# A change to a kernel

A Trainium2 kernel in Tile for eight cores. Each change is traced through the code before it is run; then its result is given, and at the end why.

## The inputs

From the reference program:

~~~python
kernel_name = 'mk_xattn_ffn_d1_seqx_r4_c7e211'
~~~

The reference program's inputs, by name, type and shape, before any split over the cores:

~~~text
x: bfloat16 [4, 512, 1024]
ctx_4096: bfloat16 [4, 64, 1024]
L0_xattn_Wq: bfloat16 [1536, 1024]
L0_xattn_Wk: bfloat16 [384, 1024]
L0_xattn_Wv: bfloat16 [384, 1024]
L0_xattn_Wo: bfloat16 [1024, 1536]
L0_ffn_w_gate: bfloat16 [2752, 1024]
L0_ffn_w_up: bfloat16 [2752, 1024]
L0_ffn_w_down: bfloat16 [1024, 2752]
~~~

## The kernel

This version passes the check below.

~~~python
from contextlib import ExitStack
from concourse import mybir, bass
from concourse.masks import make_identity
from concourse.libnrt import PhysicalAddress, get_dma_mask_from_physical, logical_to_physical_core_id
BF = mybir.dt.bfloat16
F32 = mybir.dt.float32
I8 = mybir.dt.int8
ALU = mybir.AluOpType
AF = mybir.ActivationFunctionType
X = mybir.AxisListType.X
POOL = mybir.EngineType.Pool
SCALE = 96.0 ** -0.5
GROUPS = [list(range(8))]
def input_shard_spec():
    eight = ("core_a", "core_b", "hbm")
    return {
        "x": (("core_a", "core_b"), None, None),
        "ctx_4096": (("core_a", "core_b"), None, None),
        "L0_xattn_Wq": ("hbm", None),
        "L0_xattn_Wk": ("hbm", None),
        "L0_xattn_Wv": ("hbm", None),
        "L0_xattn_Wo": (eight, None),
        "L0_ffn_w_gate": (eight, None),
        "L0_ffn_w_up": (eight, None),
        "L0_ffn_w_down": (eight, None),
    }
def kernel(tc, ins, outs):
    nc = tc.nc
    out = outs[0]
    x, ctx = ins["x"], ins["ctx_4096"]
    Wq, Wk, Wv, Wo = (ins["L0_xattn_" + n] for n in ("Wq", "Wk", "Wv", "Wo"))
    Wg, Wu, Wd = (ins["L0_ffn_w_" + n] for n in ("gate", "up", "down"))
    V, S, G, T = nc.vector, nc.scalar, nc.gpsimd, nc.tensor
    es = ExitStack()
    P0 = es.enter_context(tc.sbuf_pool(name="p0", bufs=1))
    idt = P0.tile([128, 128], BF, name="idt")
    make_identity(nc, idt[:])
    half = P0.tile([128, 1], F32, name="half")
    G.memset(half[:], -0.5)
    gu_all = [P0.tile([128, 8, 8, 344], BF, name="gu_all%d" % i) for i in range(2)]
    x1 = [P0.tile([128, 1024], F32, name="x1_%d" % c) for c in range(2)]
    xqT = [P0.tile([128, 8, 128], BF, name="xqT%d" % c) for c in range(2)]
    sx = [P0.tile([128, 1], F32, name="sx%d" % c) for c in range(2)]
    wsend = [P0.tile([128, 2752], BF, name="ws%d" % i) for i in range(2)]
    dsend = P0.tile([128, 22, 128], BF, name="dsend")
    def ln_stats(pool, src):
        st = pool.tile([128, 12], F32, name="bnst", bufs=3)
        mv = pool.tile([128, 4], F32, name="bnmv", bufs=4)
        V.bn_stats(st[:, 0:6], src[:, 0:512])
        V.bn_stats(st[:, 6:12], src[:, 512:1024])
        V.bn_aggr(mv[:, 0:2], st[:])
        V.tensor_scalar(mv[:, 2:3], mv[:, 1:2], 1e-5, None, ALU.add)
        G.tensor_tensor(mv[:, 3:4], mv[:, 2:3], half[:], ALU.pow)
        return mv
    def ln_norm(mv, src, dst):
        V.tensor_scalar(dst, src, mv[:, 0:1], mv[:, 3:4], ALU.subtract, ALU.mult)
    def absmax_scale(pool, am, s):
        n = s.shape[0]
        inv = pool.tile([128, 1], F32, name="inv", bufs=4)
        V.tensor_scalar(s, am, 1.0 / 127.0, 1e-8, ALU.mult, ALU.max)
        V.reciprocal(inv[0:n, :], s)
        return inv[0:n, :]
    def copy(eng, dst, src):
        if eng == "s":
            S.copy(dst, src)
        else:
            V.tensor_copy(dst, src)
    ae = ExitStack()
    A = ae.enter_context(tc.sbuf_pool(name="att", bufs=1))
    wo_all = A.tile([128, 8, 12, 128], BF, name="wo_all")
    aorecv = [A.tile([128, 1536], BF, name="aorecv%d" % c) for c in range(2)]
    wosend = A.tile([128, 12, 128], BF, name="wosend")
    qT = A.tile([128, 8, 512], BF, name="qT")
    kT = A.tile([128, 2, 576], BF, name="kT")
    v = A.tile([128, 4, 2, 98], BF, name="v")
    vc = A.tile([128, 2, 2, 98], BF, name="vc")
    xo = A.tile([128, 2, 1024], BF, name="xo")
    ee = ExitStack()
    e2 = ExitStack()
    E2 = e2.enter_context(tc.sbuf_pool(name="early2", bufs=1, side="right"))
    L1 = e2.enter_context(tc.sbuf_pool(name="loop", bufs=1, side="right"))
    E = ee.enter_context(tc.sbuf_pool(name="early", bufs=1, side="right"))
    aos = L1.tile([128, 3072], BF, name="aos")
    aosend = [aos[:, q * 768:(q + 1) * 768] for q in range(4)]
    ring = L1.tile([128, 18, 128], BF, name="ring")
    def blk(i, b, n=1):
        p = 2 + b if i % 2 == 0 else (11 + b if b < 7 else b - 7)
        return ring[:, p:p + n, :]
    pe1 = ExitStack()
    PE1 = pe1.enter_context(tc.psum_pool(name="ps1", bufs=1))
    pid = nc.sync.partition_id()
    G.memset(vc[:], 0.0)
    G.memset(vc[0:64, 0, :, 96:97], 1.0)
    G.memset(vc[64:128, 1, :, 96:97], 1.0)
    G.memset(v[:, :, :, 96:97], 1.0)
    G.memset(dsend[:, 21, :], 0.0)
    scratch = gu_all[1][:].rearrange("p r k o -> p (r k o)")
    def slot(i):
        return scratch[:, i * 1024:(i + 1) * 1024]
    def load(a, *parts):
        for (r0, n, w, src) in parts:
            nc.sync.dma_start(out=a[r0:r0 + n, 0:w], in_=src)
        return a
    def bank():
        return PE1.tile([128, 512], F32, name="bk", bufs=8)
    def transpose_blocks(mk, src, rows, dst, ncol=8, evict="s"):
        t = mk()[:].bitcast(BF).rearrange("p (k r) -> p k r", k=8)
        for k in range(ncol):
            T.transpose(t[:, k, 0:rows], src[0:rows, k * 128:(k + 1) * 128], idt[0:rows, 0:rows])
        copy(evict, dst, t[:, 0:ncol, 0:rows])
    xnT = E.tile([128, 8, 640], BF, name="xnT")
    wkT = aos[:, 0:1536].rearrange("p (k r) -> p k r", k=8)
    wvT = aos[:, 1536:3072].rearrange("p (k r) -> p k r", k=8)
    xt, wkv, wq = {}, {}, {}
    def load_x(t):
        xt[t] = load(slot(t), (0, 128, 1024, x[0, t * 128:(t + 1) * 128, :]))
    def load_kv(i, g):
        wkv[2 * i + g] = load(slot(5 + 2 * i + g), (0, 96, 1024, (Wk, Wv)[i][g * 96:(g + 1) * 96, :]))
    def load_q(i):
        g, j = i // 3, i % 3
        r0 = (4 * g + 3) * 96 + 32 * j
        wq[i] = load(slot(9 + i), (0, 96, 1024, Wq[(4 * g + j) * 96:(4 * g + j + 1) * 96, :]), (96, 32, 1024, Wq[r0:r0 + 32, :]))
    gu_nat = [[scratch[:, 16896 + t * 1024:17920 + t * 1024] for t in range(3)],
              [scratch[:, 19968:20992]] + [ring[:, 9 * t:9 * t + 8, :].rearrange("p b t -> p (b t)") for t in range(2)]]
    dn_nat = E2.tile([128, 2752], BF, name="dn")
    wo_nat = scratch[:, 15360:16896]
    def load_gu(wi, t):
        load(gu_nat[wi][t], (0, 128 if t < 2 else 88, 1024, (Wg, Wu)[wi][t * 128:min(344, t * 128 + 128), :]))
    load_x(0)
    load_kv(0, 0)
    load_x(1)
    load_kv(0, 1)
    load_x(2)
    load_q(0)
    load_x(3)
    cx = load(slot(4), (0, 64, 1024, ctx[0]), (64, 64, 1024, ctx[0]))
    load_q(1)
    load_kv(1, 0)
    load_kv(1, 1)
    load_gu(0, 0)
    load_gu(0, 1)
    load_gu(0, 2)
    load_q(2)
    load_gu(1, 0)
    load_q(3)
    load_gu(1, 1)
    load_gu(1, 2)
    load_q(4)
    load_q(5)
    load(dn_nat, (0, 128, 2752, Wd[:, :]))
    load(wo_nat, (0, 128, 1536, Wo[:, :]))
    for c in range(2):
        nc.sync.dma_start(out=xo[:, c, :], in_=x[0, bass.ds((pid % 2) * 128 + c * 256, 128), :])
    def x_trans(t):
        transpose_blocks(bank, xt[t], 128, xnT[:, :, t * 128:(t + 1) * 128], evict="sssv"[t])
    def prep_kv(i, wT, ev):
        for g in range(2):
            transpose_blocks(bank, wkv[2 * i + g], 96, wT[:, :, g * 96:(g + 1) * 96], evict=ev)
    wqT = {}
    wq_store = [xqT[0][:], xqT[1][:], x1[0][:].bitcast(BF)[:, 0:1024].rearrange("p (k r) -> p k r", k=8),
                x1[1][:].bitcast(BF)[:, 0:1024].rearrange("p (k r) -> p k r", k=8)]
    def wq_trans(i):
        wqT[i] = wq_store[i % 4]
        transpose_blocks(bank, wq[i], 128, wqT[i], evict="s")
    qps = {}
    def q_proj(i, mk=None, ks=(0, 8)):
        g, j = i // 3, i % 3
        if ks[0] == 0:
            qps[i] = (mk or bank)()
        ps = qps[i]
        for k in range(*ks):
            T.matmul(ps[:], lhsT=wqT[i][:, k, :], rhs=xnT[:, k, 0:512], start=k == 0, stop=k == 7)
        if ks[1] < 8:
            return
        S.activation(qT[0:96, 4 * g + j, :], ps[0:96, :], AF.Copy, scale=SCALE)
        if i == 3:
            S.activation(qT[32 * j:32 * j + 32, 4 * g + 3, :], ps[96:128, :], AF.Copy, scale=SCALE)
        else:
            V.tensor_scalar(qT[32 * j:32 * j + 32, 4 * g + 3, :], ps[96:128, :], SCALE, None, ALU.mult)
    psc = []
    def k_proj(g):
        if g == 0:
            psc.append(bank())
        ps = bank()
        lt = [wkT[:, k, g * 96:g * 96 + 96] for k in range(8)]
        for k in range(8):
            T.matmul(ps[0:96, :], lhsT=lt[k], rhs=xnT[:, k, 0:512], start=k == 0, stop=k == 7)
        for k in range(8):
            T.matmul(psc[0][0:96, g * 64:g * 64 + 64], lhsT=lt[k], rhs=xnT[:, k, 512:576], start=k == 0, stop=k == 7)
        V.tensor_copy(kT[0:96, g, 0:512], ps[0:96, :])
        if g == 1:
            V.tensor_copy(kT[0:96, :, 512:576], psc[0][0:96, 0:128].rearrange("p (g n) -> p g n", g=2))
    def v_proj(t):
        ps = bank()
        for k in range(8):
            T.matmul(ps[:, 0:192], lhsT=xnT[:, k, t * 128:(t + 1) * 128], rhs=wvT[:, k, :], start=k == 0, stop=k == 7)
        pv = ps[:, 0:192].rearrange("p (g d) -> p g d", g=2)
        if t < 4:
            S.copy(v[:, t, :, 0:96], pv)
        else:
            S.copy(vc[0:64, 0, :, 0:96], pv[0:64])
            S.copy(vc[64:128, 1, :, 0:96], pv[64:128])
    def scales(a, rows, widths):
        am = E.tile([128, 4], F32, name="wam", bufs=4)
        for i, (t, w) in enumerate(zip(a, widths)):
            V.tensor_reduce(out=am[0:rows, i:i + 1], in_=t[0:rows, 0:w], axis=X, op=ALU.max, apply_absolute_value=True)
        if len(a) > 1:
            V.tensor_reduce(out=am[0:rows, 3:4], in_=am[0:rows, 0:len(a)], axis=X, op=ALU.max)
        m = am[0:rows, 3:4] if len(a) > 1 else am[0:rows, 0:1]
        s = am[0:rows, 3:4]
        return s, absmax_scale(E, m, s)
    def requant(a, rows, n, s, inv, eng, qeng=None):
        i8 = E2.tile([128, 1024], I8, name="wi8", bufs=2)
        if qeng is None:
            S.activation(i8[0:rows, 0:n], a[0:rows, 0:n], AF.Copy, scale=inv)
        else:
            qeng.tensor_scalar(i8[0:rows, 0:n], a[0:rows, 0:n], inv, None, ALU.mult)
        dq = E2.tile([128, 1024], BF, name="wdq", bufs=4)
        eng.tensor_scalar(dq[0:rows, 0:n], i8[0:rows, 0:n], s, None, ALU.mult)
        return dq
    dqs = {}
    def quant_gu(wi, t):
        rows = 128 if t < 2 else 88
        a = gu_nat[wi][t]
        s, inv = scales([a], rows, [1024])
        dqs[wi, t] = requant(a, rows, 1024, s, inv, (G, V)[wi])
    def trans_gu(wi, t, mk=None):
        rows = 128 if t < 2 else 88
        snd = wsend[wi][:].rearrange("p (k r) -> p k r", k=8)
        transpose_blocks(mk or bank, dqs[wi, t], rows, snd[:, :, t * 128:t * 128 + rows], evict="sv"[t % 2])
    def trans_wo():
        transpose_blocks(bank, wo_nat[:, 0:1024], 128, wosend[:, 0:8, :], evict="v")
        transpose_blocks(bank, wo_nat[:, 1024:1536], 128, wosend[:, 8:12, :], ncol=4)
    dn = [dn_nat[:, c0:c0 + w] for (c0, w) in ((0, 1024), (1024, 1024), (2048, 704))]
    dns = []
    def scales_dn():
        dns.extend(scales(dn, 128, (1024, 1024, 704)))
    def quant_dn(i):
        w = dn[i].shape[1]
        dqs["d", i] = requant(dn[i], 128, w, dns[0], dns[1], G, G)
    def trans_dn(i):
        dq = dqs["d", i]
        t = mps[1][:].bitcast(BF).rearrange("p (k r) -> p k r", k=8)
        nb = dn[i].shape[1] // 128
        for k in range(nb):
            T.transpose(t[:, k, :], dq[:, k * 128:(k + 1) * 128], idt[:])
        if i == 2:
            T.transpose(t[0:64, nb, :], dq[:, 640:704], idt[:])
        copy("sv"[i % 2], dsend[:, 8 * i:8 * i + nb, :], t[:, 0:nb, :])
        if i == 2:
            S.copy(dsend[0:64, 21, :], t[0:64, nb, :])
    PE_, DVE_, ACT_ = mybir.EngineType.PE, mybir.EngineType.DVE, mybir.EngineType.Activation
    with tc.manual_schedule(engines={PE_, DVE_, POOL}):
        mv = [None] * 4
        mv[0] = ln_stats(E, xt[0])
        mv[1] = ln_stats(E, xt[1])
        prep_kv(0, wkT, "s")
        ln_norm(mv[0], xt[0], xt[0])
        x_trans(0)
        wq_trans(0)
        mv[2] = ln_stats(E, xt[2])
        ln_norm(mv[1], xt[1], xt[1])
        x_trans(1)
        mv[3] = ln_stats(E, xt[3])
        ln_norm(mv[2], xt[2], xt[2])
        transpose_blocks(bank, cx, 128, xnT[:, :, 512:640], evict="v")
        x_trans(2)
        ln_norm(mv[3], xt[3], xt[3])
        x_trans(3)
    region = tc.manual_schedule(engines={PE_, POOL})
    region.__enter__()
    quant_gu(0, 0)
    wq_trans(1)
    k_proj(0)
    quant_gu(0, 1)
    prep_kv(1, wvT, "s")
    k_proj(1)
    quant_gu(0, 2)
    wq_trans(2)
    q_proj(0)
    quant_gu(1, 0)
    wq_trans(3)
    v_proj(0)
    v_proj(1)
    trans_gu(0, 0)
    q_proj(1)
    quant_gu(1, 1)
    trans_gu(0, 1)
    wq_trans(4)
    v_proj(2)
    v_proj(3)
    quant_gu(1, 2)
    q_proj(2)
    trans_gu(0, 2)
    wq_trans(5)
    scales_dn()
    v_proj(4)
    trans_wo()
    trans_gu(1, 0)
    cc_cm = tc.collective(
        replica_groups=GROUPS,
        shared_outs=[wo_all[:], gu_all[0][:], gu_all[1][:], aorecv[0][:], aorecv[1][:]], sems=5)
    cc = cc_cm.__enter__()
    i_wo = cc.remote_dma_broadcast_einops(
        wo_all[:].rearrange("p r k o -> p r (k o)"), wosend[:].rearrange("p k o -> p (k o)"),
        remote_sem=cc.sems[0], repeat="R p f -> S p R f")
    cc.wait_inc(cc.sems[0], i_wo, acquire=[wo_all[:]])
    def bcast_gu(wi):
        inc = cc.remote_dma_broadcast_einops(
            gu_all[wi][:].rearrange("p r k o -> p r (k o)"), wsend[wi][:],
            remote_sem=cc.sems[1 + wi], repeat="R p f -> S p R f")
        cc.wait_inc(cc.sems[1 + wi], inc, acquire=[gu_all[wi][:]])
    bcast_gu(0)
    pe1.close()
    pse = ExitStack()
    PS = pse.enter_context(tc.psum_pool(name="ps2", bufs=1, reuse_waits="tile"))
    pairs = [(q, g, hp) for q, g in ((0, 0), (1, 0), (0, 1), (1, 1), (2, 0), (3, 0), (2, 1), (3, 1)) for hp in range(2)]
    at = {}
    n = len(pairs)
    scs = [PS.tile([128, 1536], F32, name="sc%d" % i) for i in range(2)]
    mps = [PS.tile([128, 512], F32, name="mp%d" % i) for i in range(2)]
    sc = {i: scs[i % 2] for i in range(len(pairs))}
    mp_turn = [0]
    def mp_tile():
        mp_turn[0] ^= 1
        return mps[mp_turn[0]]
    nms = {}
    def maxes(i, e):
        win = sc[i][:, 0:576] if e == 0 else sc[i][:, 960:1536]
        return V.tensor_reduce(out=nms[i][e][:], in_=win, axis=X, op=ALU.max, negate=True)
    def exps(i):
        a = at[i] = E2.tile([128, 1152], BF, name="at", bufs=3)
        for e in range(2):
            win = sc[i][:, 0:576] if e == 0 else sc[i][:, 960:1536]
            exp1[i] = S.activation(a[:, e * 576:(e + 1) * 576], win, AF.Exp, bias=nms[i][e][:])
    def scores(i, fill=None):
        q, g, hp = pairs[i]
        ps = sc[i]
        nms[i] = [E2.tile([128, 1], F32, name="nm%d" % e, bufs=4) for e in range(2)]
        lt = [qT[0:96, 4 * g + 2 * hp + e, q * 128:(q + 1) * 128] for e in range(2)]
        main = [kT[0:96, g, 0:512], kT[0:96, g, 512:576]]
        free = [T.matmul(ps[:, 0:512], lhsT=lt[0], rhs=main[0], start=True, stop=True),
                T.matmul(ps[:, 512:576], lhsT=lt[0], rhs=main[1], start=True, stop=True),
                T.matmul(ps[:, 960:1024], lhsT=lt[1], rhs=main[1], start=True, stop=True)]
        m0 = maxes(i, 0)
        if fill:
            fill()
        last = T.matmul(ps[:, 1024:1536], lhsT=lt[1], rhs=main[0], start=True, stop=True)
        tc.declare_no_dep(last.ins, m0.ins, reason="m0 reads banks 0 and 1, the matmul writes bank 2")
        if i - 2 in evict1:
            for f in free:
                tc.declare_no_dep(f.ins, evict1[i - 2].ins, reason="the copy reads bank 2, the matmul writes banks 0 and 1")
            for f in free[1:] + [last]:
                tc.declare_no_dep(f.ins, evict0[i - 2].ins, reason="the copy reads bank 0, the matmul writes banks 1 and 2")
    evict0, evict1, exp1 = {}, {}, {}
    def trans0(i):
        m0 = sc[i][:].bitcast(BF)[:, 0:768].rearrange("p (b t) -> p b t", b=6)
        for j, b in [(i - 1, 7), (i - 1, 8)] * (i > 0) + [(i, b) for b in range(4)]:
            tr = T.transpose(m0[:, b + 2 if j == i else b - 7, :], at[j][:, b * 128:(b + 1) * 128], idt[:])
            tc.declare_no_dep(tr.ins, exp1[i].ins, reason="the exponential reads banks 1 and 2, the transposes write bank 0")
        if i > 0:
            evict0[i] = S.copy(blk(i - 1, 7, 6) if i % 2 else ring[:, 0:6, :], m0)
        else:
            evict0[i] = S.copy(blk(i, 0, 4), m0[:, 2:6, :])
    def trans1(i):
        nb = 3 if i < n - 1 else 5
        m1 = sc[i][:].bitcast(BF)[:, 2048:2048 + nb * 128].rearrange("p (b t) -> p b t", b=nb)
        for b in range(nb):
            tr = T.transpose(m1[:, b, :], at[i][:, (b + 4) * 128:(b + 5) * 128], idt[:])
            tc.declare_no_dep(tr.ins, evict0[i].ins, reason="the copy reads bank 0, the transposes write bank 2")
        evict1[i] = V.tensor_copy(blk(i, 4, 3), m1[:, 0:3, :])
        tc.declare_no_dep(evict1[i].ins, evict0[i].ins, reason="the copies read different banks")
        if nb == 5:
            V.tensor_copy(blk(i, 7, 2), m1[:, 3:5, :])
    def pvs(i):
        q, g, hp = pairs[i]
        p = mps[0][:, 0:196].rearrange("p (h d) -> p h d", h=2)
        for e in range(2):
            o = p[:, e, 0:97]
            for b in range(4):
                T.matmul(o, lhsT=blk(i, 5 * e + b)[:, 0, :], rhs=v[:, b, g, 0:97], start=b == 0, stop=False)
            T.matmul(o, lhsT=blk(i, 4)[:, 0, :], rhs=vc[:, e, g, 0:97], start=False, stop=True)
        hd = (4 * g + 2 * hp) * 96
        rc = L1.tile([128, 2, 1], F32, name="rc", bufs=4)
        V.reciprocal(rc[:], p[:, :, 96:97])
        V.tensor_tensor(aosend[q][:, hd:hd + 192].rearrange("p (h d) -> p h d", h=2), p[:, :, 0:96],
                        rc[:].to_broadcast([128, 2, 96]), ALU.mult)
    def exchange(c):
        for arm in tc.SwitchCoreId([POOL], n=256):
            r = arm.logical % 8
            h = r % 2
            for tgt, par in ((r ^ 1, 1 - h), (r, h)):
                phys = logical_to_physical_core_id(arm.logical - r + tgt, arm.node_id_4, trn_type="TRN2")
                pa = PhysicalAddress.from_phys(phys, node_id=arm.node_id_4)
                cc.remote_dma(aorecv[c][:, 768 * h:768 * h + 768], aosend[2 * c + par], remote_sem=cc.sems[3 + c],
                              pid=pa.pnc, routing_id=pa.rid,
                              dma_engine_mask=get_dma_mask_from_physical(arm.pa.phys, phys))
        cc.wait_inc(cc.sems[3 + c], 32, acquire=[aorecv[c][:]])
    aoT = {}
    def ao_trans(c, part, mk):
        c0, nb, eng = ((0, 8, "v"), (8, 4, "s"))[part]
        if part == 0:
            aoT[c] = L.tile([128, 12, 128], BF, name="aoT", bufs=2)
        transpose_blocks(lambda: mk[:, 0:512], aorecv[c][:, c0 * 128:(c0 + nb) * 128], 128, aoT[c][:, c0:c0 + nb, :], ncol=nb, evict=eng)
    def wo_half(c, hf, ps, ks=(0, 12)):
        hs = slice(hf * 512, (hf + 1) * 512)
        for kk in range(*ks):
            T.matmul(ps[:, 0:512], lhsT=aoT[c][:, kk, :], rhs=wo_all[:, 4 * hf:4 * hf + 4, kk, :],
                     start=kk == 0, stop=kk == 11)
        if ks[1] == 12:
            V.tensor_tensor(x1[c][:, hs], ps[:, 0:512], xo[:, c, hs], ALU.add)
    xq = {}
    def ln2(c):
        xc = L.tile([128, 1024], F32, name="xc", bufs=1)
        ln_norm(ln_stats(L, x1[c]), x1[c][:], xc[:])
        am = L.tile([128, 1], F32, name="xam", bufs=2)
        V.tensor_reduce(out=am[:], in_=xc[:], axis=X, op=ALU.max, apply_absolute_value=True)
        inv = absmax_scale(L, am[:], sx[c][:])
        i8 = E2.tile([128, 1024], I8, name="wi8", bufs=2)
        S.activation(i8[:], xc[:], AF.Copy, scale=inv)
        xq[c] = wsend[c][:, 0:1024]
        V.tensor_copy(xq[c], i8[:])
    def xq_trans(c, mk):
        transpose_blocks(mk, xq[c], 128, xqT[c][:], evict="v")
    store = [lambda: mps[0], lambda: mps[1]]
    scores(0)
    trans_gu(1, 1, store[1])
    maxes(0, 1)
    exps(0)
    scores(1)
    trans_gu(1, 2, store[0])
    for i in range(3):
        quant_dn(i)
    q_proj(3, store[1])
    region.__exit__(None, None, None)
    filler = {0: lambda: q_proj(4, store[1], (0, 4)), 1: lambda: q_proj(4, None, (4, 8)),
              2: lambda: q_proj(5, store[1]),
              5: lambda: trans_dn(0), 6: lambda: trans_dn(1), 8: lambda: trans_dn(2),
              9: lambda: ao_trans(0, 0, mps[1]), 10: lambda: ao_trans(0, 1, mps[1]),
              11: lambda: wo_half(0, 0, mps[1], (0, 6)), 12: lambda: wo_half(0, 0, mps[1], (6, 12))}
    le = ExitStack()
    with tc.manual_schedule(engines={PE_, DVE_, ACT_}):
        for i in range(n):
            if i + 1 < n:
                maxes(i + 1, 1)
            trans0(i)
            if i + 1 < n:
                exps(i + 1)
            trans1(i)
            if i + 2 < n:
                scores(i + 2, filler.get(i))
            if i > 0:
                pvs(i - 1)
            if i == 4:
                ee.close()
                L = le.enter_context(tc.sbuf_pool(name="late", bufs=1, side="right", reuse_waits="tile"))
            if i == 8:
                exchange(0)
                bcast_gu(1)
        wo_half(0, 1, mps[1], (0, 6))
        pvs(n - 1)
        exchange(1)
        warm = L.tile([128, 1], F32, name="warm")
        S.activation(warm[:], half[:], AF.Silu)
        wo_half(0, 1, mps[1], (6, 12))
        ao_trans(1, 0, scs[1])
        ao_trans(1, 1, mps[0])
        ln2(0)
        wo_half(1, 0, scs[0])
        wo_half(1, 1, scs[1])
        xq_trans(0, lambda: mps[0])
        ln2(1)
    cc_cm.__exit__(None, None, None)
    le.close()
    e2.close()
    pse.close()
    ae.close()
    F = es.enter_context(tc.sbuf_pool(name="ffn", bufs=1, reuse_waits="tile"))
    PF = es.enter_context(tc.psum_pool(name="ps3", bufs=1, reuse_waits="tile"))
    down_all = F.tile([128, 8, 22, 128], BF, name="down_all")
    with tc.collective(replica_groups=GROUPS, shared_outs=[down_all[:]], sems=1) as c2:
        inc = c2.remote_dma_broadcast_einops(
            down_all[:].rearrange("p r k o -> p r (k o)"), dsend[:].rearrange("p k o -> p (k o)"),
            remote_sem=c2.sems[0], repeat="R p f -> S p R f")
        c2.wait_inc(c2.sems[0], inc, acquire=[down_all[:]])
    hq = {}
    def mm_tile():
        return PF.tile([128, 512], F32, name="mm", bufs=2)
    def gate_up(c, extra=None):
        h = F.tile([128, 2752], F32, name="h", bufs=2)
        hm = F.tile([128, 8], F32, name="hm", bufs=2)
        for R in range(8):
            if R == 6 and extra:
                extra()
            ps = PF.tile([128, 1024], F32, name="gu", bufs=3)
            for wi in range(2):
                for k in range(8):
                    T.matmul(ps[:, wi * 512:wi * 512 + 344], lhsT=xqT[c][:, k, :], rhs=gu_all[wi][:, R, k, :],
                             start=k == 0, stop=k == 7)
            sil = F.tile([128, 344], F32, name="sil", bufs=2)
            S.activation(sil[:], ps[:, 0:344], AF.Silu, scale=sx[c][:])
            hs = h[:, R * 344:(R + 1) * 344]
            V.scalar_tensor_tensor(hs, ps[:, 512:856], sx[c][:], sil[:], ALU.mult, ALU.mult)
            V.tensor_reduce(out=hm[:, R:R + 1], in_=hs, axis=X, op=ALU.max, apply_absolute_value=True)
        am = F.tile([128, 1], F32, name="ham", bufs=2)
        sh = F.tile([128, 1], F32, name="sh", bufs=2)
        V.tensor_reduce(out=am[:], in_=hm[:], axis=X, op=ALU.max)
        inv = absmax_scale(F, am[:], sh[:])
        q = F.tile([128, 2816], BF, name="hq", bufs=1)
        G.memset(q[:, 2752:2816], 0.0)
        for (c0, w) in ((0, 1024), (1024, 1024), (2048, 704)):
            i8 = F.tile([128, 1024], I8, name="hi8", bufs=2)
            S.activation(i8[:, 0:w], h[:, c0:c0 + w], AF.Copy, scale=inv)
            V.tensor_copy(q[:, c0:c0 + w], i8[:, 0:w])
        hq[c] = (q, sh)
    hqTs = {}
    def hq_trans(c):
        q = hq[c][0]
        hqT = hqTs[c] = F.tile([128, 22, 128], BF, name="hqT", bufs=2)
        for i, (c0, nb) in enumerate(((0, 8), (8, 8), (16, 6))):
            transpose_blocks(mm_tile, q[:, c0 * 128:(c0 + nb) * 128], 128, hqT[:, c0:c0 + nb, :], ncol=nb, evict="vsv"[i])
    def down(c, widths, done, extra=None):
        hqT, sh = hqTs[c], hq[c][1]
        y = F.tile([128, 1024], BF, name="y", bufs=2)
        c0 = 0
        for p, w in enumerate(widths):
            hs = slice(c0, c0 + w)
            ps = PF.tile([128, 512], F32, name="gu", bufs=3)
            for k in range(22):
                if extra and p == 1 and k == 14:
                    extra()
                T.matmul(ps[:, 0:w], lhsT=hqT[:, k, :], rhs=down_all[:, c0 // 128:(c0 + w) // 128, k, :],
                         start=k == 0, stop=k == 21)
            V.scalar_tensor_tensor(y[:, hs], ps[:, 0:w], sh[:], x1[c][:, hs], ALU.mult, ALU.add)
            done(y, hs)
            c0 += w
    with tc.manual_schedule(engines={mybir.EngineType.PE}):
        gate_up(0, lambda: xq_trans(1, mm_tile))
        gate_up(1, lambda: hq_trans(0))
    fin = gu_all[0][:].rearrange("p r k o -> p (r k o)")[:, 0:16384].rearrange("p (c r d) -> p c r d", c=2, r=8)
    with tc.collective(replica_groups=GROUPS, shared_outs=[fin], sems=7) as c3:
        def send(c, sem):
            def f(y, hs):
                sm = sem.pop(0)
                for arm in tc.SwitchCoreId([POOL], n=256):
                    r = arm.logical % 8
                    phys = logical_to_physical_core_id(arm.logical - r, arm.node_id_4, trn_type="TRN2")
                    pa = PhysicalAddress.from_phys(phys, node_id=arm.node_id_4)
                    full = get_dma_mask_from_physical(arm.pa.phys, phys)
                    bits = [e for e in range(16) if full >> e & 1][:8]
                    c3.remote_dma(fin[:, c, r, hs], y[:, hs], remote_sem=sm, pid=pa.pnc, routing_id=pa.rid,
                                  dma_engine_mask=sum(1 << e for e in bits))
                    if r == 0:
                        c3.wait_inc(sm, 64, acquire=[fin[:, c, :, hs]])
                for par in range(2):
                    dst = out.rearrange("b (t p) d -> p t b d", p=128)[:, 2 * c + par, :, hs]
                    eng = nc.scalar if par and c and hs.stop == 1024 else nc.sync
                    eng.dma_start(out=dst, in_=fin[:, c, par:8:2, hs])
            return f
        with tc.manual_schedule(engines={mybir.EngineType.PE}):
            down(0, (512, 512), send(0, list(c3.sems[0:2])), lambda: hq_trans(1))
            down(1, (256, 256, 256, 128, 128), send(1, list(c3.sems[2:7])))
    es.close()
~~~

## The check

Each version is built for the chip and then run in the instruction-level simulator with its race detector on. The run must end, and the outputs must be finite and agree with the reference within bounds. A version can fail by a data race, a semaphore race, a deadlock, NaN or inf, wrong values, a read of memory that it has not written, or a refusal by the build. The simulator fills memory that was never written with NaN and refuses most reads of bytes that still belong to an earlier tile. Tile gives a tile its slot at its first write; tiles of one tag take their slots in the order in which the code first writes them, while other ready work may be reordered; a deadlock over slots is found when the kernel is built. The race detector takes semaphore waits and drains, with what follows from them, as order. Queue order serves between TensorE's matmuls and transposes, except in the row-tile case below; on another engine it does not order a compute instruction's write after an earlier compute instruction's read, whatever the distance. It also counts as data races, when nothing orders them, two engines on one PSUM bank and 32-partition quadrant, reads included; two matmuls from different row tiles of one tiling mode into one bank and quadrant; and two Pool instructions in which different Q7 cores both read or both write the same 16 partitions, the cores being counted from each operand's start partition. A wait on an engine's compute instruction covers its earlier compute instructions. Most reads of SBUF or PSUM bytes last written under another tensor's name are refused, padding included.

## Change 1, to the kernel above

~~~diff
--- before.py
+++ after.py
@@ -347,12 +347,13 @@
             fill()
         last = T.matmul(ps[:, 1024:1536], lhsT=lt[1], rhs=main[0], start=True, stop=True)
         tc.declare_no_dep(last.ins, m0.ins, reason="m0 reads banks 0 and 1, the matmul writes bank 2")
+        maxes(i, 1)
         if i - 2 in evict1:
             for f in free:
                 tc.declare_no_dep(f.ins, evict1[i - 2].ins, reason="the copy reads bank 2, the matmul writes banks 0 and 1")
             for f in free[1:] + [last]:
                 tc.declare_no_dep(f.ins, evict0[i - 2].ins, reason="the copy reads bank 0, the matmul writes banks 1 and 2")
-    evict0, evict1, exp1 = {}, {}, {}
+    evict0, evict1, exp1, rcs = {}, {}, {}, {}
     def trans0(i):
         m0 = sc[i][:].bitcast(BF)[:, 0:768].rearrange("p (b t) -> p b t", b=6)
         for j, b in [(i - 1, 7), (i - 1, 8)] * (i > 0) + [(i, b) for b in range(4)]:
@@ -380,11 +381,14 @@
             for b in range(4):
                 T.matmul(o, lhsT=blk(i, 5 * e + b)[:, 0, :], rhs=v[:, b, g, 0:97], start=b == 0, stop=False)
             T.matmul(o, lhsT=blk(i, 4)[:, 0, :], rhs=vc[:, e, g, 0:97], start=False, stop=True)
+        rcs[i] = L1.tile([128, 2, 1], F32, name="rc", bufs=4)
+        V.reciprocal(rcs[i][:], p[:, :, 96:97])
+    def norm(i):
+        q, g, hp = pairs[i]
+        p = mps[0][:, 0:196].rearrange("p (h d) -> p h d", h=2)
         hd = (4 * g + 2 * hp) * 96
-        rc = L1.tile([128, 2, 1], F32, name="rc", bufs=4)
-        V.reciprocal(rc[:], p[:, :, 96:97])
         V.tensor_tensor(aosend[q][:, hd:hd + 192].rearrange("p (h d) -> p h d", h=2), p[:, :, 0:96],
-                        rc[:].to_broadcast([128, 2, 96]), ALU.mult)
+                        rcs[i][:].to_broadcast([128, 2, 96]), ALU.mult)
     def exchange(c):
         for arm in tc.SwitchCoreId([POOL], n=256):
             r = arm.logical % 8
@@ -425,7 +429,6 @@
     store = [lambda: mps[0], lambda: mps[1]]
     scores(0)
     trans_gu(1, 1, store[1])
-    maxes(0, 1)
     exps(0)
     scores(1)
     trans_gu(1, 2, store[0])
@@ -441,12 +444,12 @@
     le = ExitStack()
     with tc.manual_schedule(engines={PE_, DVE_, ACT_}):
         for i in range(n):
-            if i + 1 < n:
-                maxes(i + 1, 1)
             trans0(i)
             if i + 1 < n:
                 exps(i + 1)
             trans1(i)
+            if i > 1:
+                norm(i - 2)
             if i + 2 < n:
                 scores(i + 2, filler.get(i))
             if i > 0:
@@ -454,11 +457,13 @@
             if i == 4:
                 ee.close()
                 L = le.enter_context(tc.sbuf_pool(name="late", bufs=1, side="right", reuse_waits="tile"))
-            if i == 8:
+            if i == 9:
                 exchange(0)
                 bcast_gu(1)
+        norm(n - 2)
         wo_half(0, 1, mps[1], (0, 6))
         pvs(n - 1)
+        norm(n - 1)
         exchange(1)
         warm = L.tile([128, 1], F32, name="warm")
         S.activation(warm[:], half[:], AF.Silu)
~~~

### Trace

1. The hunks in order.
   - `scores` now ends its matmuls with `maxes(i, 1)`, a VectorE reduce over `sc[i][:, 960:1536]` (PSUM banks 1 and 2 of that tile) into `nms[i][1]`.
   - A dictionary `rcs` is added.
   - `pvs` keeps the reciprocal in `rcs[i]` (tag "rc", 4 slots, pool L1). The multiply moves to a new `norm(i)`, which reads `mps[0]` and writes `aosend[q]`.
   - `maxes(0, 1)` before `exps(0)` and `maxes(i + 1, 1)` at the loop head are removed.
   - The loop gains `norm(i - 2)` after `trans1(i)`.
   - `exchange(0)` and `bcast_gu(1)` move from the end of trip 8 to the end of trip 9.
   - After the loop come `norm(n - 2)` and, behind `pvs(n - 1)`, `norm(n - 1)`.

2. Does every `nms[i][1]` still get written before `exps(i)` reads it? `scores(0)` and `scores(1)` run before the loop and `scores(i + 2)` runs in trips 0 to 13, so pairs 0 to 15 each get one `maxes(i, 1)`. `exps(0)` follows `scores(0)`. `exps(i + 1)` in trip i follows `scores(i + 1)`, which is in trip i-1, or before the loop for i = 0. Each nm tag has 4 slots, and about three pairs are live at once. All reads have a writer.

3. Does the moved maximum see all its columns? Window 960:1536 is written by `free[2]` (960:1024) and `last` (1024:1536), both issued above it. The declared exemptions name `last` against `m0`, and `free` and `last` against the older evictions; none names the new reduce. Its dependencies on those two matmuls therefore stand, as does the later bank-2 transposes' dependency on it. `trans0(i)` writes bank 0 only and is exempted from `exp1[i]` alone. The reduce needs no further exemption.

4. Can the manual orders lock? On VectorE, trip i runs `trans1(i)`'s copy, `norm(i - 2)`, `maxes(i+2, 0)`, any filler work, `maxes(i+2, 1)`, then the reciprocal of pair i-1. On TensorE the order is `trans0(i)`, `trans1(i)`, three score matmuls, filler, `last`, `pvs(i - 1)`. `maxes(i+2, 1)` waits for `last`. `last` waits for `evict1[i]`, which is earlier on VectorE, and for the filler ahead of it on TensorE. `norm(i - 2)` waits for matmuls of trip i-1. Every wait points backwards in the written order.

5. Does `norm(i - 2)` read `mps[0]` before the next pair overwrites it? Trip 1 runs `pvs(0)`. Trip 2 runs `norm(0)` and then `pvs(1)`. Trip 9 runs `norm(7)` and then `pvs(8)`. Trip 15 runs `norm(13)` and then `pvs(14)`. The tail runs `norm(14)`, `pvs(15)`, `norm(15)`. The fillers use `mps[1]` only: `store[1]`, `mps[1]`, or `trans_dn`, which names `mps[1]`. `trans_gu(1, 2, store[0])` comes before the loop, and `ao_trans(1, 1, mps[0])` comes after `norm(15)`. The pair's data survives until its multiply, and the write after the read is a tracked dependency.

6. Are "rc" slots enough? `rcs[i]` is first written in trip i+1 and last read in trip i+2, so at most two of the four slots are live. `norm`'s operands are one PSUM tensor and one SBUF tensor, so VectorE's limit of one PSUM tensor input, as the Trainium skill's PSUM page gives it, is kept.

7. Is `aosend` complete for `exchange(0)`? It sends `aosend[0]` and `aosend[1]`. The q values 0 and 1 belong to pairs 0 to 7. `norm(7)` runs in trip 9, before the exchange at that trip's end, so the source is complete. That explains the shift from 8 to 9. `exchange(1)` follows `norm(15)`, so its source is complete too.

8. Who reads what `exchange(0)` delivers? It fills `aorecv[0]` and ends in `cc.wait_inc(cc.sems[3 + c], 32, acquire=[aorecv[c][:]])`. The reader is `ao_trans(0, ...)`, placed by `filler`: `9: lambda: ao_trans(0, 0, mps[1]), 10: lambda: ao_trans(0, 1, mps[1])`. The diff does not alter this table. The call `scores(i + 2, filler.get(i))` is made with the loop's i, so filler 9 runs in trip 9 inside `scores(11)`.

9. The order of trip 9, by hand: `trans0(9)`, `exps(10)`, `trans1(9)`, `norm(7)`, `scores(11, filler 9)`, `pvs(8)`, then `if i == 9:` `exchange(0)`. Within `scores(11)`, `fill()` transposes `aorecv[0][:, 0:1024]`, eight blocks, into `mps[1]` and copies them to `aoT[0][:, 0:8, :]`. In the old version the exchange closed trip 8 and this read came a trip later. Now the read is written before the sends and before the acquire.

10. Can anything else have filled `aorecv[0]`? It is a tile of pool `att`, and its only writers in the code are the `remote_dma` calls of `exchange(0)`. It is passed in `shared_outs`, which lends it to peers but writes no values. The scratch aliases live in `gu_all[1]` and do not touch it. Tile tracks by written order, so the early transposes get no wait on semaphore 3. TensorE is in manual order here, so these transposes precede trip 9's `last` and the matmuls of `pvs(8)`.

11. Could peers' data arrive by luck? A peer's send of `aosend[1]` waits for its own `norm(7)`, and its exchange is written behind its own trip 9. A core's own half of `aorecv[0]` also comes through its own `exchange(0)`, which follows the read. So on the ordinary schedule the bytes are still unwritten and NaN-filled. If the read went on, the transposes would carry NaN into `mps[1]`. A peer's write into the same bytes has no order after this read either, so a race is a second face of the same fault.

12. The other consumers: filler 10 in trip 10 and fillers 11 and 12 follow the exchange. `bcast_gu(1)` needs `wsend[1]`, which is complete before the loop, and `gu_all[1]` is first used after it. `ee.close()` in trip 4 is unaffected.

13. Weighing: the schedule changes to `maxes` and `norm` hold. The moved exchange leaves `ao_trans(0, 0)` reading `aorecv[0]` one statement group too early, with no writer before it. The forecast takes the unwritten read at the transposes ahead of the unordered remote write. The forecast is a failure on a read of never-written memory, with a data race report or NaN as the alternatives.

Verdict before the run: it reads memory that it has not written, or goes out of bounds (chance of passing: 3 in 100).

### Result

The version failed with a data race.

~~~text
concourse.bass_interp.WorkerRaceCondition: Worker process crashed during simulation: 1 (exit code 1), 2 (exit code 1), 3 (exit code 1), 6 (exit code 1), 7 (exit code 1), 8 (exit code 1)
Worker 1 raised bass_rust.RaceCondition: Multi-core race on aorecv0_119: prior op issued by core 0, current op issued by core 0 (detected on core 0)
READ(aorecv0_119) without proper synchronization with prior op WRITE(aorecv0_119) that updates collective_3_88 to 16, but this READ only waited on collective_3_88 >= 0.
Prior Instruction I-1090 :  PL RemoteDMAHostgenTriggerAnt out=[dt.bfloat16@aorecv0_119_set:[[1536, 128], [1, 768]]] in=[dt.bfloat16@aos_136_set:[[3072, 128], [1, 768]]] local_sem_update=SyncUpdate(sync_type='semaphore', id=121, ant_name='DMAHOSTGEN0_88', update_mode='sem-add-imm', update_value=16, update_reg=None) dma_engine_masks=[65535] alu_ops=[0] n_srcs=[1] n_dsts=[1] dst_core_ids=[4] dst_routing_ids=[0] dst_write_sems=[104] dst_write_sem_names=['collective_3_88'] src_core_ids=[256] src_read_sems=[256] src_read_sem_names=['']  layer=timed_kernel
Current Instruction I-5899 :  PE Ldweights wait:S[DMAHOSTGEN0_88]>=16 in=[dt.bfloat16@aorecv0_119_set:[[1536, 128], [1, 128]]] is_transpose=True tile_size=(128, 128) tile_position=(0, 0)  layer=timed_kernel
Prior Instruction Traceback:
File "kernel.py", line 461, in kernel
exchange(0)
File "kernel.py", line 399, in exchange
cc.remote_dma(aorecv[c][:, 768 * h:768 * h + 768], aosend[2 * c + par], remote_sem=cc.sems[3 + c],
Current Instruction Traceback:
File "kernel.py", line 454, in kernel
scores(i + 2, filler.get(i))
~~~

## Trying a fix

Step 9 found this: filler 9's `Ldweights` reads `aorecv0_119` before `exchange(0)` is written, so it counts 0 of `collective_3_88`'s announced 32; core 0's send adds 16 unordered. Moving the four dependent fillers one trip later restores the original gap after the exchange.

~~~diff
--- before.py
+++ after.py
@@ -440,6 +440,6 @@
               2: lambda: q_proj(5, store[1]),
               5: lambda: trans_dn(0), 6: lambda: trans_dn(1), 8: lambda: trans_dn(2),
-              9: lambda: ao_trans(0, 0, mps[1]), 10: lambda: ao_trans(0, 1, mps[1]),
-              11: lambda: wo_half(0, 0, mps[1], (0, 6)), 12: lambda: wo_half(0, 0, mps[1], (6, 12))}
+              10: lambda: ao_trans(0, 0, mps[1]), 11: lambda: ao_trans(0, 1, mps[1]),
+              12: lambda: wo_half(0, 0, mps[1], (0, 6)), 13: lambda: wo_half(0, 0, mps[1], (6, 12))}
     le = ExitStack()
     with tc.manual_schedule(engines={PE_, DVE_, ACT_}):
~~~

Both transposes of `aorecv[0]` now follow the acquire and wait for 32. Filler 13 still runs, inside `scores(15)`, the last call in the loop. `mps[1]` has no other user between trips 12 and 13, and `wo_half(0, 1, ...)` follows the finished first half. No tile or slot is added. The remaining risk is a race among the moved maxima or multiplies that the early stop hid; their dependencies look tracked. Chance of passing: 88 in 100.

The patched version passed the check.

The pass confirms that the race is gone once the four fillers are written after trip 9's exchange; no chip ran the patched version. Only the two `ao_trans` fillers read `aorecv[0]`, and only filler 9 was written too early; the other three move to stay behind it. It cures the fault, adds no needless order, and keeps the change whole, giving up only the earlier places of those fillers. "`scores(15)`, the last call in the loop" is false: it is the last `scores` call, and `pvs(12)` and trips 14 and 15 follow. No other place needs mending.

## Why change 1 failed

The settled tool fact that decides it: `cc.wait_inc` by default executes nothing, and it makes this core's later-written uses of the `acquire=` buffers wait, not its earlier-written ones. Before the change, the exchange closed trip 8, one trip ahead of filler 9, so each reader of `aorecv[0]` was written after the acquire.

On a chip this would do harm too: nothing makes TensorE wait for the arriving halves, so `aoT[0]` can take stale bytes into `x1[0]`.

The trace in hindsight. Steps 8 to 10 reached the cause; steps 11 and 13 chose the wrong symptom. Step 11 said "on the ordinary schedule the bytes are still unwritten and NaN-filled", and step 13 ranked the unwritten read ahead of "the unordered remote write". That took the written order as the order in time, both among one core's engines and across eight cores. Nothing orders this read with core 0's send, and the write was already the prior operation when the read came, so the read was reported as a race.

The message shows the write as the prior operation and names core 0 as the issuer of both write and read. Step 11's remark that a core's own half "follows the read" therefore holds for the written order only. The race that it called "a second face" is the reported kind of failure, though the write in the message is the core's own and not a peer's.

The lines that should have settled it are the `tgt` loop in `exchange`, which writes into core `r ^ 1` as well as the core itself, and the `acquire=` written after the read.

Steps 2 to 7 name no fault, and the patched version keeps the code that they cleared. Step 2's "about three pairs are live at once" is too high, without harm: `trans1(i)`'s copy waits on `exps(i)` and precedes `maxes(i + 2, 0)` on VectorE, so at most two pairs of maxima are live. Step 12's "first used after it" is loose: `gu_all[1]` serves earlier as `scratch`, and only its gathered weights are first read after the broadcast.

To carry over. When a change moves a remote exchange inside a software pipeline, check that every reader of the bytes it delivers, callbacks in a filler table included, is still written after the `wait_inc` that acquires the buffer. If one is not, forecast a race with the unordered remote write as well as an unwritten read, since the written order is not the order in time.
